# A change to a kernel

A Trainium2 kernel in raw Bass. Each change is traced through the code before it is run; then its result is given, and at the end why.

## The inputs

The reference program's inputs, by name, type and shape:

~~~text
x: float32 [16, 64, 128]
ctx_1024: float32 [16, 64, 128]
mask_1x1xSxS2_ik0: int32 [1, 1, 64, 64]
g_xattn: float32 [4]
g_ffn: float32 [4]
L0_xattn_w_q: float32 [128, 128]
L0_xattn_b_q: float32 [128]
L0_xattn_w_k: float32 [128, 128]
L0_xattn_b_k: float32 [128]
L0_xattn_w_v: float32 [128, 128]
L0_xattn_b_v: float32 [128]
L0_xattn_w_o: float32 [128, 128]
L0_xattn_b_o: float32 [128]
L0_ffn_gate_w: float32 [8, 128]
L0_ffn_gate_up_proj: float32 [8, 128, 256]
L0_ffn_down_proj: float32 [8, 128, 128]
L1_xattn_w_q: float32 [128, 128]
L1_xattn_b_q: float32 [128]
L1_xattn_w_k: float32 [128, 128]
L1_xattn_b_k: float32 [128]
L1_xattn_w_v: float32 [128, 128]
L1_xattn_b_v: float32 [128]
L1_xattn_w_o: float32 [128, 128]
L1_xattn_b_o: float32 [128]
L1_ffn_W_qkv: float32 [128, 384]
L1_ffn_b_qkv: float32 [384]
L1_ffn_W_gate: float32 [128, 8]
L1_ffn_b_gate: float32 [8]
L1_ffn_W_experts: float32 [8, 128, 128]
L1_ffn_b_experts: float32 [8, 128]
L2_xattn_W_proj: float32 [128, 128]
L2_xattn_b_proj: float32 [128]
L2_ffn_router_w1: float32 [128, 128]
L2_ffn_router_w2: float32 [128, 16]
L2_ffn_w1: float32 [16, 128, 256]
L2_ffn_w2: float32 [16, 128, 256]
L2_ffn_w3: float32 [16, 256, 128]
L3_ffn_norm_scale: float32 [128]
L3_ffn_gate_w: float32 [128, 8]
L3_ffn_gate_b: float32 [8]
L3_ffn_mlp1_w: float32 [8, 128, 512]
L3_ffn_mlp1_b: float32 [8, 512]
L3_ffn_mlp2_w: float32 [8, 256, 128]
L3_ffn_mlp2_b: float32 [8, 128]
~~~

## The kernel

This version passes the check below. Parts that the changes do not touch are left out, as marked.

~~~python
from contextlib import ExitStack
import numpy as np
import concourse.bass as bass
from concourse import mybir
ALU = mybir.AluOpType
ACT = mybir.ActivationFunctionType
AX = mybir.AxisListType.X
F32 = mybir.dt.float32
F32R = mybir.dt.float32r
BF16 = mybir.dt.bfloat16
I32 = mybir.dt.int32
P = 128
B, S, D = 16, 64, 128
T = B * S
NT = T // P
HALF = T // 2
H, DK = 16, 8
PAIR = H // 2
VW = 2 * DK + 1
QUAD = PAIR // 2
VB = QUAD * 2 * VW
# ... lines 22 to 24 left out
NM = len(MHA_GATE)
NEXT_LN = (1, 3, 4, 5)
FILL, DRAIN = 4, 4
# ... lines 28 to 33 left out
DOWN_LAG = (2, 3, 3)
TOP_C = 32
C_ID, C_ROT, C_DUP, C_PM, C_JM, C_COS, C_SIN, C_TRI = 0, 128, 256, 384, 392, 394, 458, 522
# ... lines 37 to 60 left out
def shape_constants():
# ... lines 62 to 69 left out
    rows = np.arange(P)
    for pair in range(PAIR):
        c[:, C_PM + pair] = rows // (2 * DK) == pair
    for j2 in range(2):
        c[:, C_JM + j2] = ((rows // DK) % 2 == j2) / np.sqrt(np.float32(DK))
    inv = (1.0 / 10000.0 ** (np.arange(0, DK, 2, dtype=np.float32) / DK)).astype(np.float32)
    ang = np.arange(S, dtype=np.float32)[:, None] * inv[None, :]
    ang = np.concatenate([ang, ang], axis=-1).astype(np.float32)
    c[:, C_COS:C_COS + S] = np.cos(ang).T[rows % DK]
    c[:, C_SIN:C_SIN + S] = np.sin(ang).T[rows % DK]
    c[:, C_TRI:C_TRI + 64] = np.tril(np.ones((8, 8)), -1).reshape(1, 64)
# ... lines 81 to 87 left out
        dmas += 16 * UP_DMA[f] * FFN_E[f] // 2
        splits += FFN_SPLITS[f] * FFN_E[f]
    return out
def run_experts(eng, f, body):
    body(0, True, False)
# ... lines 93 to 105 stand in the diff
def build(nc, a, comb_dram, out):
    with ExitStack() as ctx:
        def sb(name, shape, dt=F32):
            return ctx.enter_context(nc.sbuf_tensor(name, shape, dt))
        def sem(name):
            return ctx.enter_context(nc.semaphore(name))
        bank = [ctx.enter_context(nc.psum_tensor(f"bank{i}", [P, 512], F32)) for i in range(8)]
        const = sb("const", [P, C_N])
        ident = const[:, C_ID:C_ID + P]
        dup_bf = sb("dup_bf", [P, P], BF16)
        x_tok = sb("x_tok", [P, NT, D])
        x_norm = sb("x_norm", [P, NT, D])
        xn_slot = sb("xn_slot", [P, D])
        xT = sb("xT", [P, T])
# ... lines 120 to 123 left out
        stats_slot = sb("stats_slot", [P, 6])
# ... lines 125 to 131 left out
        ctxT = sb("ctxT", [P, T])
# ... lines 133 to 139 left out
        rw2 = by_feature[:, 24:40]
# ... lines 141 to 158 left out
        kT = sb("kT", [P, 2, T])
        qT = sb("qT", [P, T])
        x_rms = kT[:, 1, :].rearrange("p (t d) -> p t d", d=D)
        rot_tmp = sb("rot_tmp", [P, HALF])
        v_blk = sb("v_blk", [P, NM, B, VB])
# ... lines 164 to 167 left out
        probs = sb("probs", [P, 2, PAIR, S])
        probsT = sb("probsT", [P, 2, QUAD, P])
# ... lines 170 to 199 left out
        ctx_dup = hid[:, :, :].rearrange("p r (b d) -> p (r b) d", d=D)
# ... lines 201 to 203 left out
        rw2_pad = sb("rw2_pad", [P, 8, P])
# ... lines 205 to 214 left out
        ld_const, ld_x, ld_ctx, ld_w, ld_small, ld_late, ld_dup = (sem(n) for n in (
            "const_loaded", "x_loaded", "ctx_loaded", "proj_loaded", "small_loaded", "late_loaded", "dup_loaded"))
        k1_psum, k1_ready = sem("L1_keys_psum"), sem("L1_keys_ready")
        dve_done, pool_done, act_done = sem("dve_step_done"), sem("pool_step_done"), sem("act_step_done")
        gates_ready, consts_set, v_cleared = sem("gates_ready"), sem("consts_set"), sem("v_blocks_cleared")
# ... lines 220 to 223 left out
        mask_ready, ro_psum, q_scale_ready = sem("mask_ready"), sem("row_open_psum"), sem("q_scale_ready")
        gw_psum, gw_ready = sem("gate_w_psum"), sem("gate_w_ready")
        b1_psum, b1_ready = sem("b1_psum"), sem("b1_ready")
        proj_psum, proj_ready = sem("proj_psum"), sem("proj_ready")
        v_psum, v_ready = sem("v_psum"), sem("v_ready")
        mv_ready, rstd_ready, xn_ready = sem("mv_ready"), sem("rstd_ready"), sem("xn_ready")
        xT_psum, xT_ready = sem("xT_psum"), sem("xT_ready")
        blocks_ready, scores_done, max_ready, shift_ready = (sem(n) for n in (
            "blocks_ready", "scores_done", "max_ready", "shift_ready"))
        exp_done, pT_psum, pT_ready, pv_done = (sem(n) for n in ("exp_done", "pT_psum", "pT_ready", "pv_done"))
        inv_ready, on_ready, oT_psum, oT_ready, y_psum, x_added = (sem(n) for n in (
# ... lines 235 to 249 left out
        pad_ready, r1_psum, r1_ready, r2_psum, rsel_ready = (sem(n) for n in (
# ... lines 251 to 255 left out
        eps_added, stats_ready = sem("eps_added"), sem("stats_ready")
        v3_ready = sem("context_values_ready")
# ... lines 258 to 262 left out
        def _(sp):
            sp.dma_start(x_tok[:, :, :], tok(a["x"])).then_inc(ld_x, 16)
            sp.dma_start(ctx_tok[:, :, 0:D], tok(a["ctx_1024"])).then_inc(ld_ctx, 16)
            sp.dma_start(w_raw[:, :, :], a["projections"]).then_inc(ld_w, 16)
            sp.dma_start(we1[:, :, :], a["L1_ffn_W_experts"].rearrange("e d f -> d e f")).then_inc(ld_late, 16)
            for half in range(2):
                sp.dma_start(ctx_dup[half * S:(half + 1) * S, :, :],
                             a["ctx_1024"].rearrange("b s d -> s b d")).then_inc(ld_dup, 16)
# ... lines 271 to 313 left out
            sp.dma_start(tok(out), x_tok[:, :, :]).then_inc(stored, 16)
            sp.wait_ge(stored, 16)
        @block.tensor
        def _(pe):
            def mm(o, l, r, start=True, stop=True):
                return nc.tensor.matmul(o, l, r, start=start, stop=stop)
            def transposes_of_x(n, src, half):
                pe.wait_ge(xn_ready, NT * n + 4 * half + 4)
                for i in range(4):
                    last = nc.tensor.transpose(bank[6 + half][:, i * P:(i + 1) * P], src[:, 4 * half + i, :], ident)
                last.then_inc(xT_psum, 4)
# ... lines 325 to 348 left out
            pe.wait_ge(xT_ready, NT)
# ... lines 350 to 354 left out
            mm(bank[6][:, 64:128], row_open[0:S, :].broadcast_to([S, P]), const[0:S, C_ID:C_ID + S]).then_inc(ro_psum, 1)
            count = [0]
            def project(w, src, half):
                n = count[0]
                after(pe, proj_ready, n - 3)
                mm(bank[n % 4][:, :], w, src[:, half * HALF:(half + 1) * HALF]).then_inc(proj_psum, 1)
                count[0] += 1
            vcount = [0]
            def values(w, src, groups):
                for g in groups:
                    n = vcount[0]
                    after(pe, v_ready, n - 1)
                    for i in range(4):
                        o, first = bank[4 + n % 2][:, i * P:(i + 1) * P], (4 * g + i) * S
                        if first + P <= T:
                            last = mm(o, src[:, first:first + P], w)
                        else:
                            mm(o[0:S, :], src[:, first:first + S], w)
                            last = mm(o[S:P, :], src[:, 0:S], w)
# ... lines 374 to 377 left out
            for half in range(2):
                for w, src in ((wT[:, 1, :], ctxT), (wT[:, 4, :], ctxT), (wT[:, 0, :], xT), (wT[:, 3, :], xT)):
                    project(w, src, half)
            pe.wait_ge(wo_ready, 2)
            values(wT[:, 2, :], ctxT, range(4))
            pe.wait_ge(ld_late, 16 * 4)
            nc.tensor.transpose(bank[7][:, 0:8], gate_raw[:, :], const[0:8, C_ID:C_ID + 8]).then_inc(gw_psum, 1)
            pe.wait_ge(gw_ready, 1)
            for c in range(2):
                for k in range(2):
                    last = nc.tensor.transpose(bank[7][:, 16 + (2 * c + k) * 8:24 + (2 * c + k) * 8],
                                               b1_raw[:, 256 * c + k:256 * c + 256:2], const[0:8, C_ID:C_ID + 8])
# ... lines 390 to 446 stand in the diff
                last.then_inc(logit_psum, 1)
            def combine_transposed(i):
                pe.wait_ge(comb_ready, i)
                for t in range(NT):
                    last = nc.tensor.transpose(bank[6 + t // 4][0:8, (t % 4) * P:(t % 4 + 1) * P], comb[:, t, 0:8], ident)
                last.then_inc(combT_psum, 1)
            def ffn(f, state, between=None):
# ... lines 454 to 457 left out
                lag = DOWN_LAG[f]
                def up(e, k, c):
# ... lines 460 to 463 left out
                    if f < 2:
                        after(pe, product_ready, pair0 + local - 1)
                    else:
                        after(pe, glu_ready, local - 1)
                        after(pe, over_ready, local - 1)
# ... lines 469 to 479 left out
                def down(e, k, c, last_body=False):
# ... lines 481 to 486 left out
                    if f < 2:
# ... lines 488 to 492 left out
                        mm(o, hi, hid_lo[:, u, :], start=False, stop=stop).then_inc(down_psum, 1)
                    else:
# ... lines 495 to 497 left out
                        mm(o, w_dn[:, slot, c, :], hid[:, u, :], start=start, stop=stop).then_inc(down_psum, 1)
# ... lines 499 to 525 left out
            def normed_and_projected(n, weights):
                for half in range(2):
                    transposes_of_x(n, x_norm, half)
                    pe.wait_ge(xT_ready, NT * n + 4 * half + 4)
# ... lines 530 to 532 left out
            pe.wait_ge(xT_ready, NT * 2)
            router(0, gate_w[:, 0, :])
            for half in range(2):
                mm(bank[4 + half][:, :], wT[:, 6, :], ctxT[:, half * HALF:(half + 1) * HALF]).then_inc(k1_psum, 1)
            def values_and_weights(j):
                if j == 1:
                    pe.wait_ge(k1_ready, 2)
# ... lines 540 to 544 left out
            mha(1)
            pe.wait_ge(xT_ready, NT * 4)
            router(1, gate_w[:, 1, :])
            for half in range(2):
                project(w_qkv[:, 0:D], xT, half)
                project(w_qkv[:, D:2 * D], xT, half)
            values(w_qkv[:, 2 * D:3 * D], xT, range(4))
# ... lines 552 to 554 left out
            for t in range(NT):
                last = mm(bank[4 + t // 4][:, (t % 4) * D:(t % 4 + 1) * D], combT[:, t * P:(t + 1) * P], be[:, 0, :])
            last.then_inc(be_psum, 1)
            pe.wait_ge(proj_ready, count[0])
            for q in range(NT):
                pair, g = q // 2, q % 2
                after(pe, e1_added, 8 * (q - 1))
                for i in range(2):
                    t = 2 * pair + i
# ... lines 564 to 571 stand in the diff
            pe.wait_ge(pad_ready, 8)
            pe.wait_ge(r1_ready, 2)
            for hf in range(2):
                for i in range(8):
                    last = mm(bank[6][:, hf * S:(hf + 1) * S], rw2_pad[:, i, :],
# ... lines 577 to 579 left out
            for half in range(2):
                transposes_of_x(6, x_norm, half)
                pe.wait_ge(xT_ready, NT * 6 + 4 * half + 4)
                for i in range(4):
                    t = 4 * half + i
                    last = mm(bank[half][:, i * P:(i + 1) * P], xT[:, t * P:(t + 1) * P], ctxT[:, t * P:(t + 1) * P])
                last.then_inc(s3_psum, 1)
            for g in range(2):
                pe.wait_ge(p3_ready, g + 1)
                for i in range(4):
                    last = nc.tensor.transpose(bank[2 + g][:, i * P:(i + 1) * P], p3[:, 4 * g + i, :], ident)
# ... lines 591 to 599 left out
            pe.wait_ge(xT_ready, NT * 8)
# ... lines 601 to 603 left out
        def _(act):
# ... lines 605 to 611 left out
            act.dma_start(row_pack[:, :], a["rows"].partition_broadcast(P)).then_inc(ld_small, 16)
# ... lines 613 to 615 left out
            act.dma_start(bo_row[64:65, :, :], a["output_biases"].rearrange("(o l d) -> o l d", o=1, d=D))\
                .then_inc(ld_late, 16)
            act.dma_start(by_expert[:, :], a["by_expert"]).then_inc(ld_late, 16)
            act.dma_start(by_feature[:, 8:8 + FEATURE_N], a["by_feature"]).then_inc(ld_late, 16)
            def xT_halves(n):
                for half in range(2):
                    act.wait_ge(xT_psum, NT * n + 4 * half + 4)
                    act.copy(xT[:, half * HALF:(half + 1) * HALF], bank[6 + half][:, :]).then_inc(xT_ready, 4)
            for half in range(2):
                act.wait_ge(ctxT_psum, half + 1)
                act.copy(ctxT[:, half * HALF:(half + 1) * HALF], bank[half][:, :]).then_inc(ctxT_ready, 1)
            xT_halves(0)
            for i in range(2):
                act.wait_ge(wT_psum, i + 1)
                act.copy(wT[:, 4 * i:4 * i + 4, :], bank[2 + i][:, :].rearrange("p (i d) -> p i d", i=4))\
# ... lines 631 to 636 left out
            act.wait_ge(ld_late, 16 * 4)
            for m in range(NM):
                g = gates[0:64, MHA_GATE[m]:MHA_GATE[m] + 1]
                src = bank[4 + m // 2][0:64, (m % 2) * 256:(m % 2) * 256 + 256].rearrange("p (j d) -> p j d", j=2)
                ins = act.activation(w_out[0:64, m, :, :], src, ACT.Copy, scale=g)
                if m == 1:
                    ins.then_inc(wo_ready, 1)
            ins.then_inc(wo_ready, 1)
            for i, m in enumerate((0, 1, 3)):
                g = gates[64:65, MHA_GATE[m]:MHA_GATE[m] + 1]
# ... lines 647 to 681 stand in the diff
                pair0, exp0, dma0, split0 = state
                def split_up(e, slot):
                    act.wait_ge(up_loaded[slot], dma0 + 16 * UP_DMA[f] * (e + 1))
                    after(act, up_psum, pair0 + per * (2 * e + slot - 1))
                    n = 256 if f == 0 else 512
                    act.copy(w_up_hi[:, slot, 0:n], w_up[:, slot, 0:n]).then_inc(w_hi_ready, 1)
                def split_down(e, slot):
                    act.wait_ge(dn_loaded[slot], 16 * (exp0 // 2 + 1 + e))
                    after(act, down_psum, pair0 + per * (2 * e + slot - 1))
                    act.copy(w_dn_hi[:, slot, 0:chunks, :], w_dn[:, slot, 0:chunks, :]).then_inc(w_hi_ready, 1)
                def leading(local, u):
                    act.wait_ge(hid_ready, pair0 + local + 1)
                    after(act, down_psum, pair0 + local - RING + 1)
                    act.copy(hid_hi[:, u, :], hid[:, u, :]).then_inc(hi_ready, 1)
                def body(e, first, last):
                    for j in range(4 * chunks):
# ... lines 698 to 706 left out
                        else:
# ... lines 708 to 713 left out
                            act.activation(over[:, u, :], bank[2 * u + 1][:, :], ACT.Relu, scale=-1.0,
                                           bias=b1_col[:, c, 1, bass.ds(2 * e + slot, 1)]).then_inc(over_ready, 1)
# ... lines 716 to 725 left out
                for half in range(2):
                    ts = slice(half * HALF, (half + 1) * HALF)
                    act.wait_ge(xT_ready, NT * (2, 6, 8)[f])
                    act.copy(xT_hi[:, ts], xT[:, ts]).then_inc(x_hi_ready, 1)
# ... lines 730 to 734 left out
                for half in range(2):
                    act.wait_ge(down_psum, pair0 + per * FFN_E[f] + (1 if f == 2 else 0))
                    act.copy(outT[:, half * HALF:(half + 1) * HALF], bank[6 + half][:, :]).then_inc(outT_ready, 1)
# ... lines 738 to 754 left out
            def biased(n, dst, half, b_col):
                act.wait_ge(proj_psum, n + 1)
                act.activation(dst[:, half * HALF:(half + 1) * HALF], bank[n % 4][:, :], ACT.Identity, bias=b_col)\
                    .then_inc(proj_ready, 1)
            mha(0)
            def router_0():
                exp_of_logits(1)
                for half in range(2):
                    act.wait_ge(k1_psum, half + 1)
                    act.activation(kT[:, 1, half * HALF:(half + 1) * HALF], bank[4 + half][:, :], ACT.Identity,
                                   bias=bk1).then_inc(k1_ready, 1)
# ... lines 766 to 768 left out
            biased(8, qT, 0, bq1)
            biased(9, qT, 1, bq1)
            mha(1)
            exp_of_logits(2)
            for half in range(2):
# ... lines 774 to 781 stand in the diff
            ffn(1, states[1], router_2)
            xT_halves(6)
            for g in range(2):
                act.wait_ge(s3_ready, g + 1)
                for half in range(2):
                    rows = slice(half * S, (half + 1) * S)
                    ins = act.activation(p3[rows, 4 * g:4 * g + 4, half * S:(half + 1) * S],
                                         s3[rows, 4 * g:4 * g + 4, :], ACT.Exp, scale=float(1.0 / np.sqrt(D)))
                ins.then_inc(p3_ready, 1)
                act.wait_ge(p3T_psum, g + 1)
                act.copy(p3T[:, 4 * g:4 * g + 4, :], bank[2 + g][:, :].rearrange("p (i q) -> p i q", i=4))\
# ... lines 793 to 796 left out
        def _(pool):
# ... lines 798 to 809 left out
            link(pool.memset(rw2_pad[:, :, :], 0.0))
            pool.memset(w_out[64:65, :, :, :], 0.0).then_inc(consts_set, 1)
            pool.wait_ge(consts_set, 1)
            def rstd_of(n):
                for half in range(2):
                    ts = slice(4 * half, 4 * half + 4)
# ... lines 816 to 849 stand in the diff
                pair0, exp0, dma0, split0 = state
                def weights_of(slot, half):
                    row = comb_row[:, slot, :]
                    if f == 0:
# ... lines 854 to 864 left out
                def body(e, first, last):
                    for j in range(4 * chunks):
# ... lines 867 to 870 left out
                        if f < 2:
# ... lines 872 to 874 left out
                            after(pool, lo_ready, n - RING + 1)
# ... lines 876 to 878 left out
                        else:
                            pool.wait_ge(sigmoid_ready, local + 1)
                            after(pool, plain_ready, local - 1)
# ... lines 882 to 886 left out
                        if f < 2 and ej == per - 1 and not (last and slot):
                            split_down(e + slot, 1 - slot, before + 2)
                split_up(0, 0, 1)
                if f < 2:
# ... lines 891 to 926 stand in the diff
            for half in range(2):
                ts = slice(4 * half, 4 * half + 4)
                pool.wait_ge(mv_ready, 8 * NT + 4 * half + 4)
                link(pool.tensor_tensor(var_eps[:, ts], mv[:, ts, 0], mv[:, ts, 0], ALU.mult))
                link(pool.tensor_tensor(var_eps[:, ts], var_eps[:, ts], mv[:, ts, 1], ALU.add))
                link(pool.tensor_scalar(var_eps[:, ts], var_eps[:, ts], LN_EPS, None, ALU.add))
                pool.tensor_tensor(rstd[:, ts], var_eps[:, ts], minus_half[:, ts], ALU.pow).then_inc(rstd_ready, 4)
            ffn(2, states[2])
        @block.vector
        def _(dve):
# ... lines 937 to 943 left out
            def rotated(dst, half, b_col, r_col):
# ... lines 945 to 955 left out
                v.tensor_tensor(d, d, rot_tmp[:, :], ALU.add).then_inc(proj_ready, 2)
                count[0] += 2
            vcount = [0]
            def values(m, bias_i):
                dve.wait_ge(v_cleared, 3)
                for g in range(4):
                    n = vcount[0]
                    dve.wait_ge(v_psum, n + 1)
                    src = bank[4 + n % 2][:, :].rearrange("p (b i j c) -> p b i j c", b=4, i=QUAD, j=2)
                    for j in range(2):
                        rows = slice(j * S, (j + 1) * S)
                        bias = v_bias[rows, bias_i, :].rearrange("p (i j c) -> p i j c", i=QUAD, j=2)[:, :, j, :]
                        parts = ((0, 4, 4 * g),) if j == 0 else ((0, 4, 4 * g + 1),) if g < 3 else ((0, 3, 13), (3, 4, 0))
                        for i0, i1, b0 in parts:
                            dst = v_blk[rows, m, b0:b0 + i1 - i0, :].rearrange("p b (i j c) -> p b i j c", i=QUAD, j=2)
                            ins = v.tensor_tensor(dst[:, :, :, j, 0:2 * DK], src[rows, i0:i1, :, j, :],
                                                  bias.unsqueeze(1).broadcast_to([S, i1 - i0, QUAD, 2 * DK]), ALU.add)
                    ins.then_inc(v_ready, 1)
                    vcount[0] += 1
            def statistics(n, src, half):
                for t in range(4 * half, 4 * half + 4):
                    ins = v.bn_stats(stats[:, t, :], src[:, t, :])
                link(ins)
                for t in range(4 * half, 4 * half + 4):
                    v.bn_aggr(mv[:, t, :], stats[:, t, :]).then_inc(mv_ready, 1)
            def normed(n, half, counted=True):
                dve.wait_ge(mv_ready, NT * n + 4 * half + 4)
                dve.wait_ge(rstd_ready, NT * n + 4 * half + 4)
                for t in range(4 * half, 4 * half + 4):
                    ins = v.tensor_scalar(x_norm[:, t, :], x_tok[:, t, :], mv[:, t, 0:1], rstd[:, t:t + 1],
                                          ALU.subtract, ALU.mult)
                    if counted:
                        ins.then_inc(xn_ready, 1)
                if not counted:
                    link(ins)
            def layer_norm(n):
                statistics(n, x_tok, 0)
# ... lines 993 to 1054 stand in the diff
                if bias_i is None:
                    link(v.tensor_copy(logits[:, :, :], src))
                else:
                    link(v.tensor_tensor(logits[:, :, :], src,
                                         gate_b[:, bias_i, :].unsqueeze(1).broadcast_to([P, NT, 8]), ALU.add))
# ... lines 1060 to 1091 left out
            def add_biases(i):
                dve.wait_ge(be_psum, i)
                for g in range(2):
                    xs = x_tok[:, 4 * g:4 * g + 4, :]
# ... lines 1096 to 1098 left out
            def ffn(f, state, router):
# ... lines 1100 to 1157 left out
                for half in range(2):
                    dve.wait_ge(out_psum, 2 * f + half + 1)
                    xs = x_tok[:, 4 * half:4 * half + 4, :]
# ... lines 1161 to 1185 left out
            ins.then_inc(q_scale_ready, 1)
# ... lines 1187 to 1190 left out
            dve.wait_ge(ld_late, 16 * 4)
# ... lines 1192 to 1195 left out
            mha(0)
# ... lines 1197 to 1201 left out
            mha(1)
# ... lines 1203 to 1206 left out
            for q in range(NT):
                pair, g = q // 2, q % 2
                dve.wait_ge(e1_psum, q + 1)
                for e in range(4):
                    for i in range(2):
                        t = 2 * pair + i
                        after(dve, e1_added, n - 1)
                        v.scalar_tensor_tensor(x_tok[:, t, :], bank[2 * i + g][:, e * D:(e + 1) * D],
                                               comb[:, t, 4 * g + e:4 * g + e + 1], x_tok[:, t, :], ALU.mult, ALU.add)\
# ... lines 1216 to 1223 stand in the diff
                def over_tokens(ap):
                    return ap.unsqueeze(2).broadcast_to([P, 2, S])
                link(v.reduce_max(rcol[:, :], src, AX))
                v.tensor_tensor(rwork[:, :, :], src, over_tokens(rcol[:, :]), ALU.subtract).then_inc(dve_to_act, 1)
                dve.wait_ge(act_to_dve, 3)
# ... lines 1229 to 1248 left out
            for g in range(2):
                dve.wait_ge(s3_psum, g + 1)
                src = bank[g][:, :].rearrange("p (t k) -> p t k", t=4)
                for half in range(2):
                    rows = slice(half * S, (half + 1) * S)
                    ins = v.reduce_max(m3[rows, 4 * g:4 * g + 4], src[rows, :, half * S:(half + 1) * S], AX)
                link(ins)
                for half in range(2):
                    rows = slice(half * S, (half + 1) * S)
# ... lines 1258 to 1276 left out
            for half in range(2):
                dve.wait_ge(rstd_ready, NT * 8 + 4 * half + 4)
                for t in range(4 * half, 4 * half + 4):
                    v.scalar_tensor_tensor(x_rms[:, t, :], x_norm[:, t, :], rstd[:, t:t + 1], ns_row[:, :],
                                           ALU.mult, ALU.mult).then_inc(xn_ready, 1)
# ... lines 1282 to 1288 left out
            v.tensor_copy(row_open[:, :], x_tok[:, 0, 0:1]).then_inc(x_final, 1)
# ... lines 1290 to 1305 left out
~~~

## The check

Each version is built for the chip and then run in the instruction-level simulator with its race detector on. The run must end, and the outputs must be finite and agree with the reference within bounds. A version can fail by a data race, a semaphore race, a deadlock, NaN or inf, wrong values, a read of memory that it has not written, or a refusal by the build. The simulator fills memory that was never written with NaN and refuses most reads of bytes that still belong to an earlier tile.

## Change 1, to the kernel above

~~~diff
--- before.py
+++ after.py
@@ -93,13 +93,23 @@
     with eng.Fori(1, FFN_E[f] // 2 - 1) as e:
         body(e, False, False)
     body(FFN_E[f] // 2 - 1, False, True)
-def run_tiles(eng, tile_step):
-    for tau in range(FILL):
-        tile_step(tau, False)
-    with eng.Fori(FILL, NT) as tau:
-        tile_step(tau, True)
+def place(calls, i, pos, n, steady):
+    if steady:
+        return calls[i], pos, n * calls[i] + pos
+    at = i * n + pos
+    if not 0 <= at < n * len(calls):
+        return None
+    return calls[at // n], at % n, n * calls[0] + at
+def run_tiles(eng, calls, tile_step, before_loop=None):
+    for i in range(len(calls)):
+        for tau in range(FILL):
+            tile_step(tau, i, False)
+        if before_loop:
+            before_loop(calls[i])
+        with eng.Fori(FILL, NT) as tau:
+            tile_step(tau, i, True)
     for tau in range(NT, NT + DRAIN):
-        tile_step(tau, False)
+        tile_step(tau, len(calls) - 1, False)
 def after(eng, sem, value):
     if not (isinstance(value, int) and value <= 0):
         eng.wait_ge(sem, value)
@@ -390,57 +400,65 @@
             last.then_inc(b1_psum, 1)
             pe.wait_ge(q_scale_ready, 1)
             pe.wait_ge(b1_ready, 1)
-            def mha(m):
+            def mha(*calls):
                 pe.wait_ge(proj_ready, count[0])
                 pe.wait_ge(v_ready, vcount[0])
-                if m == 3:
+                if 3 in calls:
                     pe.wait_ge(v3_ready, 2)
-                def step(b, s, steady, tau):
-                    gb = B * m + b
-                    def live(lag):
-                        return steady or 0 <= b - lag < B
-                    if live(0):
-                        pe.wait_ge(blocks_ready, 2 * gb + 2)
-                        after(pe, shift_ready, gb - 1)
+                def step(tau, s, i, steady):
+                    u = 1 - s
+                    at = place(calls, i, 2 * tau + s, B, steady)
+                    if at:
+                        m, b, g = at
+                        pe.wait_ge(blocks_ready, 2 * g + 2)
+                        after(pe, shift_ready, g - 1)
                         if m < 2:
                             mm(bank[s][:, :], dup_bf[:, :], mask_low[:, :].unsqueeze(1).broadcast_to([P, PAIR, S]),
                                stop=False)
                         mm(bank[s][:, :], q_blk[:, s, :, :], k_blk[:, s, :, :], start=m >= 2).then_inc(scores_done, 1)
-                    if live(1):
-                        u = 1 - s
-                        pe.wait_ge(exp_done, gb)
-                        after(pe, pT_ready, gb - 1)
-                        for i in range(QUAD):
-                            last = nc.tensor.transpose(bank[2][:, i * P:(i + 1) * P],
-                                                       probs[:, u, 2 * i:2 * i + 2, :], ident)
+                    at = place(calls, i, 2 * tau + s - 1, B, steady)
+                    if at:
+                        m, b, g = at
+                        pe.wait_ge(exp_done, g + 1)
+                        after(pe, pT_ready, g)
+                        for c in range(QUAD):
+                            last = nc.tensor.transpose(bank[2][:, c * P:(c + 1) * P],
+                                                       probs[:, u, 2 * c:2 * c + 2, :], ident)
                         last.then_inc(pT_psum, 1)
-                    if live(2):
-                        pe.wait_ge(pT_ready, gb - 1)
-                        after(pe, on_ready, gb - 3)
-                        v = v_blk[:, m, b - 2, :].rearrange("p (i c) -> p i c", i=QUAD)
-                        for i in range(QUAD):
-                            last = mm(bank[4 + s][:, i * 2 * VW:(i + 1) * 2 * VW], probsT[:, s, i, :], v[:, i, :])
+                    at = place(calls, i, 2 * tau + s - 2, B, steady)
+                    if at:
+                        m, b, g = at
+                        pe.wait_ge(pT_ready, g + 1)
+                        after(pe, on_ready, g - 1)
+                        v = v_blk[:, m, b, :].rearrange("p (i c) -> p i c", i=QUAD)
+                        for c in range(QUAD):
+                            last = mm(bank[4 + s][:, c * 2 * VW:(c + 1) * 2 * VW], probsT[:, s, c, :], v[:, c, :])
                         last.then_inc(pv_done, 1)
-                    if live(3):
-                        u = 1 - s
-                        pe.wait_ge(on_ready, gb - 2)
-                        after(pe, oT_ready, gb - 3)
+                    at = place(calls, i, 2 * tau + s - 3, B, steady)
+                    if at:
+                        m, b, g = at
+                        pe.wait_ge(on_ready, g + 1)
+                        after(pe, oT_ready, g)
                         nc.tensor.transpose(bank[6][:, u * P:(u + 1) * P], o_norm[:, u, :, :, :], ident)\
                             .then_inc(oT_psum, 1)
-                    if s == 1 and (steady or 0 <= tau - 2 < NT):
-                        pe.wait_ge(oT_ready, gb - 3)
-                        after(pe, x_added, NT * m + tau - 2)
+                def tile_step(tau, i, steady):
+                    step(tau, 0, i, steady)
+                    step(tau, 1, i, steady)
+                    at = place(calls, i, tau - 2, NT, steady)
+                    if at:
+                        m, t, g = at
+                        pe.wait_ge(oT_ready, 2 * g + 2)
+                        after(pe, x_added, g)
                         mm(bank[7][:, 0:D], oT[:, 0, :], w_out[:, m, 0, :], stop=False)
                         mm(bank[7][:, 0:D], oT[:, 1, :], w_out[:, m, 1, :], start=False).then_inc(y_psum, 1)
-                def tile_step(tau, steady):
-                    for s in range(2):
-                        step(2 * tau + s, s, steady, tau)
-                    if steady or 0 <= tau - 4 < NT:
+                    at = place(calls, i, tau - 4, NT, steady)
+                    if at:
+                        m, t, g = at
                         n = NEXT_LN[m]
-                        pe.wait_ge(xn_ready, NT * n + tau - 3)
-                        after(pe, xT_ready, NT * n + tau - 4)
+                        pe.wait_ge(xn_ready, NT * n + t + 1)
+                        after(pe, xT_ready, NT * n + t)
                         nc.tensor.transpose(bank[3][:, 0:P], xn_slot[:, :], ident).then_inc(xT_psum, 1)
-                run_tiles(pe, tile_step)
+                run_tiles(pe, calls, tile_step)
             def router(i, w):
                 for t in range(NT):
                     last = mm(bank[7][:, t * 8:(t + 1) * 8], xT[:, t * P:(t + 1) * P], w)
@@ -564,8 +582,7 @@
                     last = mm(bank[2 * i + g][:, :], xT[:, t * P:(t + 1) * P], we1[:, 4 * g:4 * g + 4, :])
                 last.then_inc(e1_psum, 1)
             pe.wait_ge(e1_added, 8 * NT)
-            mha(2)
-            mha(3)
+            mha(2, 3)
             pe.wait_ge(xT_ready, NT * 6)
             for half in range(2):
                 mm(bank[4 + half][:, :], rw1[:, :], xT[:, half * HALF:(half + 1) * HALF]).then_inc(r1_psum, 1)
@@ -647,35 +664,39 @@
                 link(act.activation(w_out[64:65, m, 0, :], bo_row[64:65, i, :], ACT.Copy, scale=g))
             act.wait_ge(gw_psum, 1)
             act.copy(gate_w[:, 0, :], bank[7][:, 0:8]).then_inc(gw_ready, 1)
-            def mha(m):
-                def step(b, s, steady, tau):
-                    gb = B * m + b
-                    def live(lag):
-                        return steady or 0 <= b - lag < B
-                    if live(1):
-                        u = 1 - s
-                        act.wait_ge(pT_psum, gb)
-                        after(act, pv_done, gb - 2)
+            def mha(*calls):
+                def step(tau, s, i, steady):
+                    u = 1 - s
+                    at = place(calls, i, 2 * tau + s - 1, B, steady)
+                    if at:
+                        m, b, g = at
+                        act.wait_ge(pT_psum, g + 1)
+                        after(act, pv_done, g - 1)
                         act.copy(probsT[:, u, :, :], bank[2][:, :].rearrange("p (i q) -> p i q", i=QUAD))\
                             .then_inc(pT_ready, 1)
-                    if live(0):
-                        act.wait_ge(shift_ready, gb + 1)
-                        after(act, pT_psum, gb - 1)
+                    at = place(calls, i, 2 * tau + s, B, steady)
+                    if at:
+                        m, b, g = at
+                        act.wait_ge(shift_ready, g + 1)
+                        after(act, pT_psum, g - 1)
                         act.activation(probs[:, s, :, :], shifted[:, s, :, :], ACT.Exp).then_inc(exp_done, 1)
-                    if live(3):
-                        u = 1 - s
-                        act.wait_ge(oT_psum, gb - 2)
+                    at = place(calls, i, 2 * tau + s - 3, B, steady)
+                    if at:
+                        m, b, g = at
+                        act.wait_ge(oT_psum, g + 1)
                         if s == 1:
-                            after(act, y_psum, NT * m + tau - 1)
+                            after(act, y_psum, place(calls, i, tau - 1, NT, steady)[2])
                         act.copy(oT[0:64, :, u * S:(u + 1) * S],
                                  bank[6][0:64, u * P:(u + 1) * P].rearrange("p (j q) -> p j q", j=2)).then_inc(oT_ready, 1)
-                def tile_step(tau, steady):
-                    for s in range(2):
-                        step(2 * tau + s, s, steady, tau)
-                    if steady or 0 <= tau - 4 < NT:
-                        act.wait_ge(xT_psum, NT * NEXT_LN[m] + tau - 3)
-                        act.copy(xT[:, bass.ds((tau - 4) * P, P)], bank[3][:, 0:P]).then_inc(xT_ready, 1)
-                run_tiles(act, tile_step)
+                def tile_step(tau, i, steady):
+                    step(tau, 0, i, steady)
+                    step(tau, 1, i, steady)
+                    at = place(calls, i, tau - 4, NT, steady)
+                    if at:
+                        m, t, g = at
+                        act.wait_ge(xT_psum, NT * NEXT_LN[m] + t + 1)
+                        act.copy(xT[:, bass.ds(t * P, P)], bank[3][:, 0:P]).then_inc(xT_ready, 1)
+                run_tiles(act, calls, tile_step)
             def ffn(f, state, router):
                 chunks = FFN_C[f]
                 per = 2 * chunks
@@ -774,8 +795,7 @@
                 biased(10 + 2 * half, qT, half, bqs)
                 biased(11 + 2 * half, kT[:, 0, :], half, bks)
             combT_halves(2)
-            mha(2)
-            mha(3)
+            mha(2, 3)
             for half in range(2):
                 act.wait_ge(r1_psum, half + 1)
                 act.activation(r1[:, half * HALF:(half + 1) * HALF], bank[4 + half][:, :], ACT.Silu).then_inc(r1_ready, 1)
@@ -816,34 +836,43 @@
                     pool.wait_ge(mv_ready, NT * n + 4 * half + 4)
                     link(pool.tensor_scalar(var_eps[:, ts], mv[:, ts, 1], LN_EPS, None, ALU.add))
                     pool.tensor_tensor(rstd[:, ts], var_eps[:, ts], minus_half[:, ts], ALU.pow).then_inc(rstd_ready, 4)
-            def mha(m, q_src, k_src, ready):
-                def step(b, s):
-                    gb = B * m + b
+            def mha(*calls):
+                def step(tau, s, i, steady):
+                    at = place(calls, i, 2 * tau + s, B, steady)
+                    if not at:
+                        return
+                    m, b, g = at
+                    q_src, k_src = ((qT, kT[:, 0, :]), (qT, kT[:, 1, :]), (qT, kT[:, 0, :]), (xT, ctxT))[m]
                     cols = bass.ds(b * S, S)
-                    after(pool, scores_done, gb - 1)
+                    if m == 3 and not steady:
+                        pool.wait_ge(xT_ready, NT * NEXT_LN[2] + b // 2 + 1)
+                    after(pool, scores_done, g - 1)
                     pool.tensor_tensor(q_blk[:, s, :, :], q_src[:, cols].unsqueeze(1).broadcast_to([P, 2, S]),
                                        q_scale[:, 0 if m < 2 else 1, :, :], ALU.mult).then_inc(blocks_ready, 1)
                     pool.tensor_tensor(k_blk[:, s, :, :], k_src[:, cols].unsqueeze(1).broadcast_to([P, PAIR, S]),
                                        const[:, C_PM:C_PM + PAIR].unsqueeze(2).broadcast_to([P, PAIR, S]), ALU.mult)\
                         .then_inc(blocks_ready, 1)
-                def tile_step(tau, steady):
-                    if steady or tau < NT:
-                        step(2 * tau, 0)
-                        step(2 * tau + 1, 1)
-                    if steady or 0 <= tau - 4 < NT:
-                        pool.wait_ge(mv_ready, NT * NEXT_LN[m] + tau - 3)
+                def tile_step(tau, i, steady):
+                    step(tau, 0, i, steady)
+                    step(tau, 1, i, steady)
+                    at = place(calls, i, tau - 4, NT, steady)
+                    if at:
+                        m, t, g = at
+                        pool.wait_ge(mv_ready, NT * NEXT_LN[m] + t + 1)
                         pool.tensor_tensor(var_slot[:, :], mv_slot[:, 1:2], eps_col[:, :], ALU.add).then_inc(eps_added, 1)
-                        pool.wait_ge(eps_added, NT * m + tau - 3)
+                        pool.wait_ge(eps_added, g + 1)
                         pool.tensor_tensor(rstd_slot[:, :], var_slot[:, :], minus_half[:, 0:1], ALU.pow)\
                             .then_inc(rstd_ready, 1)
-                ready(0)
-                for tau in range(FILL):
-                    tile_step(tau, False)
-                ready(1)
-                with pool.Fori(FILL, NT) as tau:
-                    tile_step(tau, True)
-                for tau in range(NT, NT + DRAIN):
-                    tile_step(tau, False)
+                def halves_ready(m):
+                    if m == 3:
+                        pool.wait_ge(xT_ready, NT * (NEXT_LN[2] + 1))
+                    else:
+                        pool.wait_ge(proj_ready, (8, 10, 14)[m])
+                pool.wait_ge(q_scale_ready, 1)
+                pool.wait_ge(proj_ready, (4, 9, 12)[calls[0]])
+                if calls[0] == 1:
+                    pool.wait_ge(k1_ready, 2)
+                run_tiles(pool, calls, tile_step, halves_ready)
             def ffn(f, state):
                 chunks = FFN_C[f]
                 per = 2 * chunks
@@ -891,36 +920,11 @@
                     split_down(0, 0, 2)
                 run_experts(pool, f, body)
             states = ffn_states()
-            def ready_by_count(first, second, own_keys=False):
-                def wait(half):
-                    pool.wait_ge(proj_ready, (first, second)[half])
-                    pool.wait_ge(q_scale_ready, 1)
-                    if own_keys:
-                        pool.wait_ge(k1_ready, 2)
-                return wait
-            rstd_of(0)
-            pool.memset(v_blk[:, :, :, :], 0.0).then_inc(v_cleared, 1)
-            pool.wait_ge(v_cleared, 1)
-            ones = v_blk[:, :, :, :].rearrange("p m b (i j c) -> p (m b i) j c", i=QUAD, j=2)
-            for j in range(2):
-                pool.memset(ones[j * S:(j + 1) * S, :, j, VW - 1:VW], 1.0).then_inc(v_cleared, 1)
-                pool.wait_ge(v_cleared, j + 2)
-            pool.wait_ge(ld_dup, 32)
-            for j in range(2):
-                rows = slice(j * S, (j + 1) * S)
-                dst = v_blk[rows, 3, :, :].rearrange("p b (i j c) -> p b i j c", i=QUAD, j=2)[:, :, :, j, 0:2 * DK]
-                src = ctx_dup[rows, :, :].rearrange("p b (i j c) -> p b i j c", i=QUAD, j=2)[:, :, :, j, :]
-                pool.tensor_copy(dst, src).then_inc(v3_ready, 1)
-                pool.wait_ge(v3_ready, j + 1)
-            pool.wait_ge(ld_late, 16 * 4)
-            for i in range(8):
-                pool.tensor_copy(rw2_pad[:, i, i::8], rw2[:, :]).then_inc(pad_ready, 1)
-            mha(0, qT, kT[:, 0, :], ready_by_count(4, 8))
+            mha(0)
             ffn(0, states[0])
             rstd_of(2)
-            mha(1, qT, kT[:, 1, :], ready_by_count(9, 10, True))
-            mha(2, qT, kT[:, 0, :], ready_by_count(12, 14))
-            mha(3, xT, ctxT, lambda half: pool.wait_ge(xT_ready, NT * 5))
+            mha(1)
+            mha(2, 3)
             ffn(1, states[1])
             rstd_of(6)
             rstd_of(7)
@@ -993,62 +997,65 @@
                 statistics(n, x_tok, 1)
                 normed(n, 0)
                 normed(n, 1)
-            def mha(m):
-                def step(b, s, steady):
-                    gb = B * m + b
-                    def live(lag):
-                        return steady or 0 <= b - lag < B
-                    if live(0):
+            def mha(*calls):
+                def subtract_max(tau, s, i, steady):
+                    at = place(calls, i, 2 * tau + s, B, steady)
+                    if at:
+                        m, b, g = at
                         scores = bank[s][:, :].rearrange("p (h k) -> p h k", h=PAIR)
-                        dve.wait_ge(scores_done, gb + 1)
+                        dve.wait_ge(scores_done, g + 1)
                         v.reduce_max(row_max[:, s, :], scores, AX).then_inc(max_ready, 1)
-                        dve.wait_ge(max_ready, gb + 1)
-                        after(dve, exp_done, gb - 1)
+                        dve.wait_ge(max_ready, g + 1)
+                        after(dve, exp_done, g - 1)
                         v.tensor_tensor(shifted[:, s, :, :], scores,
                                         row_max[:, s, :].unsqueeze(2).broadcast_to([P, PAIR, S]), ALU.subtract)\
                             .then_inc(shift_ready, 1)
-                def normalise(b, s, steady):
-                    gb = B * m + b
-                    if steady or 0 <= b - 2 < B:
-                        dve.wait_ge(pv_done, gb - 1)
+                def normalise(tau, s, i, steady):
+                    at = place(calls, i, 2 * tau + s - 2, B, steady)
+                    if at:
+                        m, b, g = at
+                        dve.wait_ge(pv_done, g + 1)
                         o = bank[4 + s][:, 0:VB].rearrange("p (h c) -> p h c", h=PAIR)
                         v.reciprocal(inv_sum[:, s, :], o[:, :, VW - 1]).then_inc(inv_ready, 1)
-                        dve.wait_ge(inv_ready, gb - 1)
-                        after(dve, oT_psum, gb - 3)
+                        dve.wait_ge(inv_ready, g + 1)
+                        after(dve, oT_psum, g - 1)
                         for j2 in range(2):
                             rows = slice(j2 * S, (j2 + 1) * S)
                             ins = v.tensor_tensor(o_norm[rows, s, 0, :, :], o[rows, :, j2 * DK:(j2 + 1) * DK],
                                                   inv_sum[rows, s, :].unsqueeze(2).broadcast_to([S, PAIR, DK]), ALU.mult)
                         ins.then_inc(on_ready, 1)
-                def tile_step(tau, steady):
-                    def live(lag):
-                        return steady or 0 <= tau - lag < NT
-                    n = NEXT_LN[m]
-                    if live(3):
-                        dve.wait_ge(x_added, NT * m + tau - 2)
-                    step(2 * tau, 0, steady)
-                    if live(3):
-                        v.bn_stats(stats_slot[:, :], x_tok[:, bass.ds(tau - 3, 1), :].rearrange("p o d -> p (o d)"))\
+                def tile_step(tau, i, steady):
+                    stat = place(calls, i, tau - 3, NT, steady)
+                    norm = place(calls, i, tau - 4, NT, steady)
+                    if stat:
+                        dve.wait_ge(x_added, stat[2] + 1)
+                    subtract_max(tau, 0, i, steady)
+                    if stat:
+                        v.bn_stats(stats_slot[:, :], x_tok[:, bass.ds(stat[1], 1), :].rearrange("p o d -> p (o d)"))\
                             .then_inc(stats_ready, 1)
-                    normalise(2 * tau, 0, steady)
-                    if live(4):
-                        dve.wait_ge(rstd_ready, NT * n + tau - 3)
-                        dve.wait_ge(xT_psum, NT * n + tau - 4)
-                        v.tensor_scalar(xn_slot[:, :], x_tok[:, bass.ds(tau - 4, 1), :].rearrange("p o d -> p (o d)"),
+                    normalise(tau, 0, i, steady)
+                    if norm:
+                        m, t, g = norm
+                        dve.wait_ge(rstd_ready, NT * NEXT_LN[m] + t + 1)
+                        dve.wait_ge(xT_psum, NT * NEXT_LN[m] + t)
+                        v.tensor_scalar(xn_slot[:, :], x_tok[:, bass.ds(t, 1), :].rearrange("p o d -> p (o d)"),
                                         mv_slot[:, 0:1], rstd_slot[:, :], ALU.subtract, ALU.mult).then_inc(xn_ready, 1)
-                    if live(3):
-                        dve.wait_ge(stats_ready, NT * m + tau - 2)
-                        dve.wait_ge(xn_ready, NT * n + tau - 3)
-                    step(2 * tau + 1, 1, steady)
-                    if live(3):
+                    if stat:
+                        m, t, g = stat
+                        dve.wait_ge(stats_ready, g + 1)
+                        dve.wait_ge(xn_ready, NT * NEXT_LN[m] + t)
+                    subtract_max(tau, 1, i, steady)
+                    if stat:
                         v.bn_aggr(mv_slot[:, :], stats_slot[:, :]).then_inc(mv_ready, 1)
-                    normalise(2 * tau + 1, 1, steady)
-                    if live(2):
-                        xs = x_tok[:, bass.ds(tau - 2, 1), :].rearrange("p o d -> p (o d)")
-                        dve.wait_ge(y_psum, NT * m + tau - 1)
+                    normalise(tau, 1, i, steady)
+                    at = place(calls, i, tau - 2, NT, steady)
+                    if at:
+                        m, t, g = at
+                        xs = x_tok[:, bass.ds(t, 1), :].rearrange("p o d -> p (o d)")
+                        dve.wait_ge(y_psum, g + 1)
                         v.tensor_tensor(xs, xs, bank[7][:, 0:D], ALU.add).then_inc(x_added, 1)
-                run_tiles(dve, tile_step)
-                dve.wait_ge(xn_ready, NT * (NEXT_LN[m] + 1))
+                run_tiles(dve, calls, tile_step)
+                dve.wait_ge(xn_ready, NT * (NEXT_LN[calls[-1]] + 1))
             def top2_router(i, k, bias_i):
                 dve.wait_ge(logit_psum, i + 1)
                 src = bank[7][:, 0:NT * 8].rearrange("p (t e) -> p t e", t=NT)
@@ -1216,8 +1223,7 @@
                             .then_inc(e1_added, 1)
                         n += 1
             dve.wait_ge(e1_added, n)
-            mha(2)
-            mha(3)
+            mha(2, 3)
             def choice_router():
                 dve.wait_ge(r2_psum, 1)
                 src = bank[6][:, 0:2 * S].rearrange("p (f s) -> p f s", f=2)
~~~

### Trace

1. Hunks in the diff's order.
 - `place` and `run_tiles`: the tile loop now takes a list of calls. It fills for each call, drains once, and takes an optional `before_loop`.
 - PE `mha(*calls)`: banks 0 to 7, with `blocks_ready`, `scores_done`, `exp_done`, `pT_*`, `pv_done`, `on_ready`, `oT_*`, `y_psum`, `x_added`, `xn_ready`, `xT_psum`. Its calls become `mha(2, 3)`.
 - ACT `mha(*calls)`: `probsT`, `probs`, `oT`, `xT`. Its calls become `mha(2, 3)`.
 - Pool `mha(*calls)`: `q_blk`, `k_blk`, `var_slot`, `rstd_slot`, a new `halves_ready`, and source selection by `m`.
 - Pool top level: `ready_by_count` goes, and so do the lines from `rstd_of(0)` through the `rw2_pad` copies. The calls become `mha(0)`, `mha(1)`, `mha(2, 3)`.
 - DVE `mha(*calls)`: `row_max`, `shifted`, `inv_sum`, `o_norm`, `stats_slot`, `mv_slot`, `x_tok`. Its calls become `mha(2, 3)`.

2. `place` by hand, with B = 16 and calls (2, 3).
 - i = 0, tau = 0, s = 0, lag 1: at = -1, which gives None.
 - i = 0, tau = 4, steady, s = 0, lag 3: (2, 5, 37), as `gb - 3` gave before.
 - i = 1, tau = 0, s = 0, lag 3: at = 13, which gives (2, 13, 45). Lag 0 gives at = 16, which is (3, 0, 48).
 - Drain, i = 1, tau = 11, s = 1, lag 0: at = 16 + 23 = 39, which gives None.
 The global index runs on without a gap from 32 to 63. Old `gb + 1` at lag 0 is `g + 1`, and old `gb` at lag 1 is `g + 1`, so the counts translate.

3. Does PE keep its semaphore values? Old lag 2 waited `pT_ready, gb - 1`, which with g = gb - 2 is `g + 1`. Old `after(pe, on_ready, gb - 3)` is `g - 1`. Old lag 3 `on_ready, gb - 2` is `g + 1`, and `oT_ready, gb - 3` is `g`. For the output product, at s = 1 and gb = 2·tau + 1, the old `oT_ready, gb - 3` is 2·tau - 2, and the new `2 * g + 2` with g = tau - 2 gives the same. All agree.

4. ACT at the seam: can `place(calls, i, tau - 1, NT, steady)[2]` index None? It is reached only when s == 1 and 2·tau + 1 - 3 = 2(tau - 1) is in range, so tau - 1 is in range as well. No None is indexed.

5. Layer-norm counts at the seam: `NEXT_LN` is (1, 3, 4, 5), so calls 2 and 3 use 32 + t and 40 + t, which is continuous. The DVE wait `xT_psum, NT * NEXT_LN[m] + t` gives 39 for the last tile of call 2 and 40 for the first of call 3.

6. Could the Pool read `xT` too early in call 3? In the fill it waits for `NT * NEXT_LN[2] + b // 2 + 1`: 33 for b = 0 and 36 for b = 6, the tile holding those columns. Before the loop it waits for `NT * 5` = 40. Tile 7 of call 2 belongs to step tau = 3 of i = 1 on every engine, ahead of the Pool's wait, so that wait needs nothing the Pool issues later. The seam looks closed.

7. The removed Pool block, with its increments listed.
 - `rstd_of(0)`: two halves, `.then_inc(rstd_ready, 4)` each, 8 in all.
 - `pool.memset(v_blk[:, :, :, :], 0.0).then_inc(v_cleared, 1)` plus two memsets of ones: `v_cleared` reaches 3.
 - Two copies into `v_blk[rows, 3, ...]`: `v3_ready` reaches 2.
 - Eight copies into `rw2_pad`: `pad_ready` reaches 8.
 Does another hunk put them back? The Pool `mha` hunk ends at `run_tiles(pool, calls, tile_step, halves_ready)`. The top-level hunk goes straight from `states = ffn_states()` to `mha(0)`, and its 11 new lines are three of context and eight calls. No `+` line names `v_cleared`, `v3_ready`, `pad_ready` or `rstd_of(0)`.

8. Could an unprinted line supply them? Unprinted lines are the same before and after. Previously the Pool waited `v_cleared, 1`, then `j + 2`, and DVE waited for 3. The three removed increments met those values exactly.

9. The waits that lose their source.
 - DVE `values`: `dve.wait_ge(v_cleared, 3)` now sees 0.
 - DVE `normed(n, half)` for n = 0: `dve.wait_ge(rstd_ready, NT * n + 4 * half + 4)` wants 4 and then 8.
 - PE: `pe.wait_ge(v3_ready, 2)` when 3 is in calls, and `pe.wait_ge(pad_ready, 8)`.

10. Run from the start. The first layer norm needs `rstd_ready` >= 4. The Pool goes to `mha(0)` and waits for `q_scale_ready` and `proj_ready` >= 4. PE stands at `pe.wait_ge(xT_ready, NT)` before `project`. ACT's `xT_halves(0)` waits for `xT_psum` 4, which comes from `transposes_of_x`, which waits for `xn_ready` 4, which DVE gives only after `rstd_ready`. The Pool therefore waits on projections that wait on the reciprocal deviation the Pool no longer computes. The line calling layer norm 0 is unprinted. Even without that leg, `values` on DVE stops at `v_cleared` 3, `v_ready` never rises, and PE stops at `pe.wait_ge(v_ready, vcount[0])`.

11. Would an unwritten read come first? `v_blk` is now never cleared and `rw2_pad` holds only zeros, but the readers of `v_blk` stand behind `v_ready` or `v3_ready`, and the `rw2_pad` matmuls behind `pad_ready`. The hang comes before either. The Trainium skill (Debugging Trainium Hangs) lists an unsatisfiable set of semaphore waits as a usual cause of a kernel-level hang.

12. Weighing: the pipelined seam in steps 2 to 6 holds, but the Pool's set-up block has gone with its increments. The missing `rstd_ready` and `v_cleared` values are certain on every schedule and are met in the opening phase, before any wrong value can reach an output. The run is expected to stop with the engines waiting for ever.

Verdict before the run: it deadlocks (chance of passing: 2 in 100).

### Result

The version deadlocked.

~~~text
DeadlockException: Deadlock detected!
simulate(): machine quiescent with 44 timeline(s) still parked — deadlock:
  core 0 I-2780: parked on SemWait { wait: SyncWait { sync_type: semaphore, id: 137, ant_name: Some("xT_psum"), wait_mode: sem_ge_imm, wait_value: Some(4), wait_reg: None }, receive_overhead_ns: 4 }
  core 0 I-286: parked on SemWait { wait: SyncWait { sync_type: semaphore, id: 136, ant_name: Some("xn_ready"), wait_mode: sem_ge_imm, wait_value: Some(4), wait_reg: None }, receive_overhead_ns: 29 }
  core 
~~~

## Trying a fix

Steps 7 to 10 found it. The `xT_psum` wait for 4 is ACT's in `xT_halves(0)`; the `xn_ready` wait for 4 is PE's in `transposes_of_x`, both starved by the deleted `rstd_of(0)`. The message is cut. Pool needs its whole set-up block back before `mha(0)`.

~~~diff
--- before.py
+++ after.py
@@ -921,4 +921,21 @@
                 run_experts(pool, f, body)
             states = ffn_states()
+            rstd_of(0)
+            pool.memset(v_blk[:, :, :, :], 0.0).then_inc(v_cleared, 1)
+            pool.wait_ge(v_cleared, 1)
+            ones = v_blk[:, :, :, :].rearrange("p m b (i j c) -> p (m b i) j c", i=QUAD, j=2)
+            for j in range(2):
+                pool.memset(ones[j * S:(j + 1) * S, :, j, VW - 1:VW], 1.0).then_inc(v_cleared, 1)
+                pool.wait_ge(v_cleared, j + 2)
+            pool.wait_ge(ld_dup, 32)
+            for j in range(2):
+                rows = slice(j * S, (j + 1) * S)
+                dst = v_blk[rows, 3, :, :].rearrange("p b (i j c) -> p b i j c", i=QUAD, j=2)[:, :, :, j, 0:2 * DK]
+                src = ctx_dup[rows, :, :].rearrange("p b (i j c) -> p b i j c", i=QUAD, j=2)[:, :, :, j, :]
+                pool.tensor_copy(dst, src).then_inc(v3_ready, 1)
+                pool.wait_ge(v3_ready, j + 1)
+            pool.wait_ge(ld_late, 16 * 4)
+            for i in range(8):
+                pool.tensor_copy(rw2_pad[:, i, i::8], rw2[:, :]).then_inc(pad_ready, 1)
             mha(0)
             ffn(0, states[0])
~~~

The block restores `rstd_ready` 8, `v_cleared` 3, `v3_ready` 2 and `pad_ready` 8 in the old order, so every starved wait has its source. The seam between calls 2 and 3 then runs for the first time. Its counts continue, and the Pool issues tile 7's `rstd_ready` before waiting for `xT_ready` 40, so no cycle shows. A race at that seam, or one in an unprinted line, is the remaining risk and looks small. Chance of passing: 90 in 100.

The patched version passed the check.

The run confirms that the restored block lets the whole check pass, with the two merged calls in place; the patched version was not run on a chip. The patch cures the fault, adds no order that the kernel lacked before, and gives up no part of the pipelining. Its pieces returned together, so no run shows which of them the message needed. That layer norm 0 is the starved wait rests, as step 10 says, on an unprinted call.

## Why change 1 failed

The rule comes from the code: a `wait_ge` passes only if some engine still issues the increments that it counts. Before the change the Pool's set-up block stood ahead of its first `mha`, so its increments did not depend on any projection. A chip would hang too: the Trainium skill's page on debugging hangs lists unsatisfiable semaphore waits as a cause (not run).

The trace in hindsight. The verdict before the run was right. Steps 7 and 9 decided it, by listing each removed increment against its surviving wait. Two places in step 10 are false, though the verdict does not rest on them. PE does not stand at `pe.wait_ge(xT_ready, NT)`: it stops in `transposes_of_x`, as the message's `xn_ready` park shows. On the `v_cleared` leg PE would stop inside its own `values`, where `after(pe, v_ready, n - 1)` wants 1 at n = 2, before it reaches `pe.wait_ge(v_ready, vcount[0])` in `mha`. The patched version's pass supports steps 2 to 6 on the seam between calls 2 and 3, in the simulator only.

To carry over. When a change removes or replaces lines, list every `then_inc` among the removed ones. For each, find the added line that issues it again, or see that no remaining wait still counts it.
